# A change to a kernel

A Trainium2 kernel in raw Bass. Each change is traced through the code before it is run; then its result is given, and at the end why.

## The inputs

From the reference program:

~~~python
kernel_name = 'mk_gnn_resnorm_d1_gnn_r64_60270e'
_drawn_inputs = setup_inputs
def setup_inputs(seed: int=0):
    np.random.seed(seed)
    _w = jnp.asarray
    def _rec_inputs():
        import jax
        import jax.numpy as jnp
        _gk = jax.random.key(seed)
        x = -0.000202 + 1 * jax.random.normal(jax.random.fold_in(_gk, 1), (50000, 128), jnp.float32)
        src = jax.random.randint(jax.random.fold_in(_gk, 2), (12500,), 0, 50000, jnp.int32)
        dst = jnp.minimum((50000 * jax.random.uniform(jax.random.fold_in(_gk, 3), (12500,)) ** 2.0).astype(jnp.int32), 49999)
        _o = jnp.argsort(dst, stable=True)
        src = src[_o]
        dst = dst[_o]
        edge_attr_128 = -5.16925e-05 + 1.00005 * jax.random.normal(jax.random.fold_in(_gk, 11), (12500, 128), jnp.float32)
        return (x, src, dst, edge_attr_128)
    x, src, dst, edge_attr_128 = _rec_inputs()
    def _L0_gnn_setup():
        import jax, jax.numpy as jnp
        import numpy as np
        N_NODES = 50000
        N_EDGES = 12500
        X_DIM = 128
        HID = 128
        IN_CH = X_DIM + HID
        OUT_CH = 128
        key = jax.random.key(seed)
        ks = jax.random.split(key, 10)
        x = jax.random.normal(ks[0], (N_NODES, X_DIM), dtype=jnp.float32)
        edge_index = jax.random.randint(ks[1], (2, N_EDGES), 0, N_NODES, dtype=jnp.int64)
        edge_attr = jax.random.normal(ks[2], (N_EDGES, HID), dtype=jnp.float32)
        def lin(k, fan_in, fan_out):
            k1, k2 = jax.random.split(k)
            bound = 1.0 / np.sqrt(fan_in)
            W = jax.random.uniform(k1, (fan_in, fan_out), minval=-bound, maxval=bound, dtype=jnp.float32)
            b = jax.random.uniform(k2, (fan_out,), minval=-bound, maxval=bound, dtype=jnp.float32)
            return (W, b)
        W0, b0 = lin(ks[3], IN_CH, HID)
        W2, b2 = lin(ks[4], HID, HID)
        W3, b3 = lin(ks[5], HID, OUT_CH)
        return {'x': x, 'edge_index': edge_index, 'edge_attr': edge_attr, 'W0': W0, 'b0': b0, 'W2': W2, 'b2': b2, 'W3': W3, 'b3': b3}
    _L0_gnn_all = _L0_gnn_setup()
    _L0_gnn_in = {k: v for k, v in _L0_gnn_all.items() if k in ('W0', 'b0', 'W2', 'b2', 'W3', 'b3')}
    del _L0_gnn_all
    return {'x': x, 'src': src, 'dst': dst, 'edge_attr_128': edge_attr_128, 'L0_gnn_W0': _L0_gnn_in['W0'], 'L0_gnn_b0': _L0_gnn_in['b0'], 'L0_gnn_W2': _L0_gnn_in['W2'], 'L0_gnn_b2': _L0_gnn_in['b2'], 'L0_gnn_W3': _L0_gnn_in['W3'], 'L0_gnn_b3': _L0_gnn_in['b3']}
def setup_inputs(seed=0):
    import zlib
    import numpy as np
    out = dict(_drawn_inputs(seed))
    spreads = {}
    factors = {'L0_gnn_b0': 5.114}
    for name, (base, spread) in spreads.items():
        noise = np.random.default_rng([zlib.crc32(name.encode()), seed]).standard_normal(out[name].shape)
        drawn = base * np.exp(spread * noise) if base else spread * noise
        out[name] = jnp.asarray(drawn.astype(out[name].dtype))
    for name, factor in factors.items():
        out[name] = (out[name] * factor).astype(out[name].dtype)
    return out
~~~

## The kernel

This version passes the check below. Parts that the changes do not touch are left out, as marked.

~~~python
from contextlib import ExitStack
import concourse.bass as bass
from concourse import mybir
ALU = mybir.AluOpType
ACT = mybir.ActivationFunctionType
AX_X = mybir.AxisListType.X
F32 = mybir.dt.float32
BF16 = mybir.dt.bfloat16
I32 = mybir.dt.int32
P = 128
J = 4
EPS = 1e-5
# ... lines 13 to 17 left out
PAD = 2.0 ** 127
def gnn_resnorm(nc, x, src, attr, W0, b0, W2, b2, W3, b3, x_items, pairs, word_rows, key_rows, out):
    N, F = x.shape
    E = src.shape[0]
    EP = 125
    EC = E // EP
    assert F == P and E == EP * EC and EC % J == 0 and EC <= P
    assert N <= KEY_MASK and N < SKIP and E <= 2 ** ID_BITS and E < P * P
    ROWS = J * P
    COLS = J * EP
    ND = -(-N // ROWS)
    NE = EC // J
    WORD_ROWS = -(-E // P)
    ROW_BITS = 9
    assert ROWS == 1 << ROW_BITS
# ... lines 33 to 38 stand in the diff
        ITEMS.append(("edge", g))
        if g < NE - 1:
            ITEMS += [("dense", len(ITEMS) - g - 1 + n) for n in range(DENSE_BETWEEN)]
    LAST = len(ITEMS)
    ITEMS.append(("last", 0))
    NI = len(ITEMS)
    DENSE_AT = [c for c in range(NI) if ITEMS[c][0] == "dense"]
    EDGE_AT = [c for c in range(NI) if ITEMS[c][0] == "edge"]
    assert [ITEMS[c][1] for c in DENSE_AT] == list(range(ND)) and [ITEMS[c][1] for c in EDGE_AT] == list(range(NE))
    LOG = 7
    def distances(k, low, high):
        return [1 << b for b in reversed(range(k)) if low <= b < high]
    first = sum(([("flip", k - 1, 0)] * (k > 1) + [("compare", k, d) for d in distances(k, 0, LOG)]
                 for k in range(1, LOG + 1)), [])
    GROUPS = [first[n:n + 7] for n in range(0, len(first), 7)]
    TURNED_FROM = len(GROUPS)
# ... lines 55 to 60 left out
    NET_AT = [1]
    for group in GROUPS:
        NET_AT.append((NET_AT[-1] + len(group)) % 2)
    SORT_AT = 1
    KEY_AT = SORT_AT + len(GROUPS)
    PAIR_X = {2 + 3 * g // 2: g for g in range(NE)}
    PAIR_ATTR = {2 + g: g for g in range(NE)}
    SUM_LEAD = 1
    SUMS = {EDGE_AT[g] - SUM_LEAD: g for g in range(NE)}
    END_AT = max(SUMS) + 2
    STEPS_END = NI + 5
    FUSED_FROM = 3
    assert max(PAIR_X) + 4 < min(SUMS) and KEY_AT + 5 < min(SUMS) and END_AT <= LAST
    with ExitStack() as ctx:
        def sb(name, shape, dt=F32):
            return ctx.enter_context(nc.sbuf_tensor(name, shape, dt))
        def psum(name):
# ... lines 78 to 88 stand in the diff
        w3 = sb("w3", [P, P])
        w3c = sb("w3c", [P, P])
        b_in = sb("b_in", [P, 3])
        w3_sum = sb("w3_sum", [P, 1])
        w3_mean = sb("w3_mean", [P, 1])
        minus_one = sb("minus_one", [P, 1])
        bias_x = sb("bias_x", [P, 1])
        bias1 = sb("bias1", [P, 1])
        neg_bias1 = sb("neg_bias1", [P, 1])
        bias2 = sb("bias2", [P, 1])
        neg_bias2 = sb("neg_bias2", [P, 1])
        bias_rest = sb("bias_rest", [P, 2])
        bias_low = sb("bias_low", [P, 2], BF16)
        bias_parts = sb("bias_parts", [P, 2, 3])
        bias_rows = sb("bias_rows", [P, 2, P], BF16)
        ones_row = sb("ones_row", [P, J * P], BF16)
        eps = sb("eps", [P, 1])
        diff_i = sb("diff_i", [P, P], I32)
        diff = sb("diff", [P, P])
        prow_i = sb("prow_i", [P, 1], I32)
        prow_f = sb("prow_f", [P, 1])
        ident = sb("ident", [P, P])
        center = sb("center", [P, P])
        zeros = sb("zeros", [P, P])
        next_row = sb("next_row", [P, P])
        first_row = sb("first_row", [P, P])
        last_row = sb("last_row", [P, P])
        word_i = sb("word_i", [P, P], I32)
        edge_id = sb("edge_id", [P, EC], I32)
        word_half = sb("word_half", [P, P], I32)
        word_gray = sb("word_gray", [P, P], I32)
        flips = sb("flips", [P, LOG + 2, P], I32)
        src_i = sb("src_i", [P, EC], I32)
        src_high = sb("src_high", [P, EC], I32)
        net = sb("net", [P, 2, P])
        words = sb("words", [P, EP])
        keyA_i = sb("keyA_i", [P, EP], I32)
        keyA = sb("keyA", [P, EP])
        key_i = sb("key_i", [P, EC], I32)
        key = sb("key", [P, EC])
        edge_i = sb("edge_i", [P, EC], I32)
        dup = sb("dup", [P, 3, EP])
        target = sb("target", [P, EP])
        target_i = sb("target_i", [P, EC], I32)
        end_next = sb("end_next", [P, 1])
        end_before = sb("end_before", [P, 1])
        end_dup = sb("end_dup", [P, 1])
        end_target = sb("end_target", [P, 1])
        end_i = sb("end_i", [P, 2], I32)
        firsts = sb("firsts", [P, EC])
        ends = sb("ends", [P, EC])
        goes_on = sb("goes_on", [P, EC])
        stops = sb("stops", [P, EC])
        end_mask = sb("end_mask", [P, EC])
        keyB = sb("keyB", [P, SLOTS, COLS])
        same = sb("same", [P, 2 * J, EP])
        x_early = sb("x_early", [P, SLOTS, J, P])
        pair_edge = sb("pair_edge", [P, EC, 2 * P])
        dense_need = sb("dense_need", [P, NE], I32)
        x_end = sb("x_end", [P, P])
        sumT = sb("sumT", [P, SUM_SLOTS, COLS])
        end_parts = sb("end_parts", [P, EC, 2])
        tails = sb("tails", [P, EC])
        lastT = sb("lastT", [P, EC])
        last_sum = sb("last_sum", [P, P])
        end_sumT = sb("end_sumT", [P, EC])
        x_sb = sb("x_sb", [P, SLOTS, J * P])
        xT = sb("xT", [P, SLOTS, J * P])
        e1 = sb("e1", [P, 2, J * P])
        e2 = sb("e2", [P, 2, J * P])
# ... lines 159 to 166 stand in the diff
        weights_loaded = sem("weights_loaded")
        src_loaded = sem("src_loaded")
        consts_made = sem("consts_made")
        dve_chain = sem("dve_chain")
        setup_mm = sem("setup_mm")
        b3_ready = sem("b3_ready")
        biases_ready = sem("biases_ready")
        net_done = sem("net_done")
        net_turned = sem("net_turned")
        keyA_ready = sem("keyA_ready")
        keys_stored = sem("keys_stored")
        key_ready = sem("key_ready")
        edge_ready = sem("edge_ready")
        words_stored = sem("words_stored")
        words_loaded = sem("words_loaded")
        words_turned = sem("words_turned")
        key_mm = sem("key_mm")
        target_known = sem("target_known")
        target_turned = sem("target_turned")
        target_ready = sem("target_ready")
        ends_ready = sem("ends_ready")
        same_ready = sem("same_ready")
        same_free = sem("same_free")
        sum_ready = sem("sum_ready")
        parts_ready = sem("parts_ready")
        last_ready = sem("last_ready")
        last_turned = sem("last_turned")
        last_sum_ready = sem("last_sum_ready")
        end_sum_mm = sem("end_sum_mm")
        end_sum_ready = sem("end_sum_ready")
        x_end_loaded = sem("x_end_loaded")
        turn_ready = sem("turn_ready")
        xT_ready = sem("xT_ready")
# ... lines 200 to 209 left out
        log_ready = sem("log_ready")
        seed_ready = sem("seed_ready")
        newton_step = sem("newton_step")
        rstd_ready = sem("rstd_ready")
        o_ready = sem("o_ready")
# ... lines 215 to 224 left out
        def at_least(eng, semaphore, value):
            if value > 0:
                eng.wait_ge(semaphore, value)
        def got(g):
            return 16 * J * (g // SLOTS + 1)
        def is_dense(c):
            return ITEMS[c][0] == "dense"
        def item_in(c):
            return 0 <= c < NI
        def blocks(c):
            return 1 if c == LAST else J
        def rows(c):
            return P if is_dense(c) else EC if c == LAST else EP
# ... lines 238 to 251 left out
        def _(sp):
# ... lines 253 to 262 left out
            def load(d):
                if d >= SLOTS:
                    sp.wait_ge(xT_ready, DENSE_AT[d - SLOTS] + 1)
                sp.dma_start(x_sb[:, d % SLOTS, :], x_items[d * P:(d + 1) * P, :]).then_inc(x_loaded[d % SLOTS], 16)
            def store(d):
                sp.wait_ge(o_ready, DENSE_AT[d] + 1)
# ... lines 269 to 280 left out
                last = min(E, ROWS * (g + 1))
                sp.dma_start(pairs[ROWS * g:last, P:2 * P], attr[ROWS * g:last, :]).then_inc(attr_paired, 16)
            def load_keys(g):
                k = g % SLOTS
                at_least(sp, same_ready, J * (g - SLOTS + 1))
                sp.dma_start(keyB[:, k, :],
                             key_rows[g * COLS:g * COLS + COLS].rearrange("(a e) -> a e", a=1).to_broadcast([P, COLS]))\
                    .then_inc(keyB_loaded[k], 16)
            for c in range(AHEAD):
                load(c)
            for c in range(STEPS_END):
                if c == KEY_AT:
                    sp.wait_ge(net_done, DONE[-1])
                    sp.dma_start(word_rows.rearrange("(c e) -> c e", e=P), net[0:WORD_ROWS, NET_AT[-1], :]).then_inc(words_stored, 16)
                    sp.wait_ge(words_stored, 16)
# ... lines 296 to 303 stand in the diff
                if c in PAIR_ATTR:
                    pair_attr(PAIR_ATTR[c])
                if c in PAIR_X:
                    pair_x(PAIR_X[c])
                if c == KEY_AT + 2:
                    sp.wait_ge(keyA_ready, 1)
                    sp.dma_start(key_rows.rearrange("(c e) -> c e", e=EP), keyA[0:EC, :]).then_inc(keys_stored, 16)
                if c == KEY_AT + 4:
                    sp.wait_ge(keys_stored, 16)
                    for g in range(SLOTS):
                        load_keys(g)
                if c in SUMS and SUMS[c] + SLOTS < NE:
                    load_keys(SUMS[c] + SLOTS)
            confirm(ND - 2)
            confirm(ND - 1)
        @block.gpsimd
        def _(pool):
# ... lines 321 to 325 left out
            def fetch_x(g):
                k = g % SLOTS
                at_least(pool, x_paired[k], 16 * (g // SLOTS))
# ... lines 329 to 333 left out
            def gather(g):
# ... lines 335 to 337 left out
                for c in range(J * g, J * g + J):
                    nc.gpsimd.indirect_dma_start(
                        out=pair_edge[0:EP, c, :], out_offset=None, in_=pairs[:, :],
                        in_offset=bass.IndirectOffsetOnAxis(ap=edge_i[0:EP, c:c + 1], axis=0),
                    ).then_inc(pair_got[k], 16)
            def scatter_out(g):
                need = pool.value_load(dense_need[0:1, g:g + 1], min_val=2, max_val=ND)
                pool.wait_ge(o_ready, EDGE_AT[g] + 1)
                pool.wait_ge(dense_out, need)
                pool.sem_inc(scatter_on, 1)
                for c in range(J * g, J * g + J):
                    nc.gpsimd.indirect_dma_start(
                        out=out[:, :], out_offset=bass.IndirectOffsetOnAxis(ap=target_i[0:EP, c:c + 1], axis=0),
                        in_=pair_edge[0:EP, c, 0:P], in_offset=None, bounds_check=N - 1, oob_is_err=False,
# ... lines 352 to 361 left out
            pool.wait_ge(ends_ready, 1)
# ... lines 363 to 366 left out
            pool.wait_ge(target_ready, 1)
# ... lines 368 to 370 left out
            pool.wait_ge(o_ready, LAST + 1)
            nc.gpsimd.indirect_dma_start(
                out=out[:, :], out_offset=bass.IndirectOffsetOnAxis(ap=end_i[0:EC, 1:2], axis=0),
                in_=x_end[0:EC, :], in_offset=None, bounds_check=N - 1, oob_is_err=False,
            ).then_inc(scattered, 16)
            pool.wait_ge(scattered, 16 * (EC + 1))
        @block.tensor
        def _(pe):
            T = nc.tensor
            def small_products():
                pe.wait_ge(weights_loaded, 16 * 7)
                pe.wait_ge(b3_ready, 1)
                T.matmul(l1_ps[0][:, 0:1], w2[:], minus_one[:], start=True, stop=True)
                T.matmul(l2_ps[0][:, 0:1], center[:], b_in[:, 2:3], start=True, stop=False)
                T.matmul(l2_ps[0][:, 0:1], w3c[:], minus_one[:], start=False, stop=True).then_inc(setup_mm, 1)
                pe.wait_ge(b3_ready, 2)
                T.matmul(z_ps[0][:, 0:1], w0x[:], bias_x[:], start=True, stop=True).then_inc(setup_mm, 1)
# ... lines 388 to 412 stand in the diff
                        if half == 0:
                            pe.wait_ge(pair_got[g % SLOTS], got(g))
                            at_least(pe, sum_ready, g)
# ... lines 416 to 432 stand in the diff
            def layer1(s, c):
                n = cols(c)
                pe.wait_ge(xT_ready, c + 1)
                at_least(pe, h1_ready, c - 1)
                ps = l1_ps[c % 2][:, 0:n]
                alone = is_dense(c) and not fused(s, 1)
                mm = T.matmul(ps, w0x[:], xT[:, c % SLOTS, 0:n], start=True, stop=alone)
                if alone:
                    mm.then_inc(l1_ready, 1)
                elif is_dense(c):
                    add_bias(ps, 0, n, l1_ready)
                elif c == LAST:
                    pe.wait_ge(end_sum_ready, 1)
                    T.matmul(ps, w0e[:], end_sumT[:, :], start=False, stop=True).then_inc(l1_ready, 1)
                else:
                    g = ITEMS[c][1]
                    pe.wait_ge(sum_ready, g + 1)
                    T.matmul(ps, w0e[:], sumT[:, g % SUM_SLOTS, 0:n], start=False, stop=True).then_inc(l1_ready, 1)
            def turn(c):
                q = rows(c)
                if c == LAST:
# ... lines 454 to 465 stand in the diff
                pe.wait_ge(h1_ready, c + 1)
                at_least(pe, h2_ready, c - 1)
                mm = T.matmul(l2_ps[c % 2][:, 0:n], w2[:], h1[:, c % 2, 0:n], start=True, stop=not fused(s, 2))
                if fused(s, 2):
                    add_bias(l2_ps[c % 2][:, 0:n], 1, n, l2_ready)
                else:
                    mm.then_inc(l2_ready, 1)
# ... lines 473 to 481 stand in the diff
            small_products()
            for c in range(STEPS_END):
                if c == FUSED_FROM:
                    pe.wait_ge(biases_ready, 3)
                if c == END_AT:
                    end_sums()
                parts = []
                if item_in(c - 1):
                    parts.append(lambda: layer1(c, c - 1))
                if item_in(c) and not is_dense(c):
                    parts.append(lambda: turn(c))
                if item_in(c - 2):
                    parts.append(lambda: layer2(c, c - 2))
                if item_in(c - 3):
# ... lines 496 to 499 left out
                elif SORT_AT + TURNED_FROM <= c < KEY_AT:
                    beside = [lambda: None, lambda: turn_net(c - SORT_AT - TURNED_FROM)]
                elif c == KEY_AT + 1:
                    beside = [lambda: None, lambda: None, turn_words]
                elif c == KEY_AT + 2:
                    beside = [lambda: None, lambda: None, row_keys]
                elif c == KEY_AT + 3:
                    beside = [lambda: None, lambda: None, turn_target]
                elif c in SUMS:
                    beside = sums(SUMS[c])
                run(parts, beside)
        @block.scalar
        def _(act):
            A = nc.scalar
            def copy_sums(g):
                n = COLS
# ... lines 516 to 522 stand in the diff
                    d = ITEMS[c][1]
                    act.wait_ge(x_loaded[d % SLOTS], 16 * (d // SLOTS + 1))
# ... lines 525 to 531 stand in the diff
                n = cols(c)
                act.wait_ge(ready, c + 1)
                at_least(act, free, c - 1)
                A.activation(e[:, c % 2, 0:n], ps[:, 0:n], ACT.Exp, bias=bias[:, 0:1]).then_inc(done, 1)
            def squares(c):
# ... lines 537 to 552 stand in the diff
                parts = []
                if item_in(c - 1):
                    parts.append(lambda: exp(c - 1, l1_ps[(c - 1) % 2], l1_ready, minus_one if fused(c, 1) and is_dense(c - 1) else bias1, e1,
                                             h1_ready, exp1_ready))
                if item_in(c):
                    parts.append(lambda: turned(c))
                if item_in(c - 2):
                    parts.append(lambda: exp(c - 2, l2_ps[c % 2], l2_ready, minus_one if fused(c, 2) else bias2, e2,
                                             h2_ready, exp2_ready))
                if c in SUMS:
                    parts.append(lambda: copy_sums(SUMS[c]))
                if item_in(c - 3):
                    parts.append(lambda: squares(c - 3))
                run(parts, [])
        @block.vector
        def _(dve):
            chain = [0]
            def link(ins):
                chain[0] += 1
                ins.then_inc(dve_chain, 1)
                dve.wait_ge(dve_chain, chain[0])
            V = nc.vector
            def constants():
                V.memset(zeros[:], 0.0)
                V.memset(minus_one[:], -1.0)
                V.memset(eps[:], EPS)
                V.memset(ones_row[:], 1.0)
                V.memset(net[:, 0, :], PAD)
# ... lines 581 to 583 left out
                link(V.tensor_copy(diff[:], diff_i[:]))
                V.tensor_scalar(ident[:], diff[:], 0.0, None, ALU.is_equal)
                link(V.tensor_scalar(center[:], diff[:], 0.0, -1.0 / P, ALU.is_equal, ALU.add))
            def row_constants():
                V.tensor_scalar(next_row[:], diff[:], 1.0, None, ALU.is_equal)
                V.tensor_scalar(first_row[:], zeros[:], prow_f[:, 0:1], 0.0, ALU.add, ALU.is_equal)
                V.tensor_scalar(last_row[:], zeros[:], prow_f[:, 0:1], float(EP - 1), ALU.add, ALU.is_equal)
            def biases():
                dve.wait_ge(weights_loaded, 16 * 7)
                link(V.reduce_sum(w3_sum[:], w3[:], AX_X))
                link(V.tensor_scalar(w3_mean[:], w3_sum[:], 1.0 / P, None, ALU.mult))
                V.tensor_scalar(w3c[:], w3[:], w3_mean[:, 0:1], None, ALU.subtract).then_inc(b3_ready, 1)
                dve.wait_ge(setup_mm, 1)
                V.tensor_copy(bias_x[:], l2_ps[0][:, 0:1]).then_inc(b3_ready, 1)
                link(V.tensor_scalar(bias2[:], l1_ps[0][:, 0:1], b_in[:, 1:2], None, ALU.add))
                V.tensor_scalar(neg_bias2[:], bias2[:], -1.0, None, ALU.mult)
                dve.wait_ge(setup_mm, 2)
                link(V.tensor_tensor(bias1[:], b_in[:, 0:1], z_ps[0][:, 0:1], ALU.subtract))
                V.tensor_scalar(neg_bias1[:], bias1[:], -1.0, None, ALU.mult).then_inc(biases_ready, 1)
            def split_biases():
                V.tensor_scalar(bias_rest[:, 0:1], bias1[:], 1.0, None, ALU.add)
                link(V.tensor_scalar(bias_rest[:, 1:2], bias2[:], 1.0, None, ALU.add))
                for part in range(3):
                    link(V.tensor_copy(bias_low[:], bias_rest[:]))
                    if part < 2:
                        link(V.tensor_copy(bias_parts[:, :, part], bias_low[:]))
                        link(V.tensor_tensor(bias_rest[:], bias_rest[:], bias_parts[:, :, part], ALU.subtract))
                    else:
# ... lines 612 to 619 stand in the diff
                V.tensor_scalar(flips[:, LOG, :], word_i[:], LOG - 1, SIGN, ALU.logical_shift_right, ALU.logical_shift_left)
                V.tensor_scalar(flips[:, LOG + 1, :], word_i[:], 1, SIGN, ALU.logical_shift_right, ALU.logical_shift_left)
                V.tensor_scalar(edge_id[0:EP, :], edge_id[0:EP, :], TOP, None, ALU.bitwise_or)
                dve.wait_ge(src_loaded, 16)
                link(V.tensor_scalar(src_high[0:EP, :], src_i[0:EP, :], ID_BITS, None, ALU.logical_shift_left))
                V.tensor_tensor(word_gray[:], word_i[:], word_half[:], ALU.bitwise_xor)
                link(V.tensor_tensor(net[0:EP, 0, 0:EC].bitcast(I32), src_high[0:EP, :], edge_id[0:EP, :],
                                     ALU.bitwise_or))
                V.tensor_tensor(net[:, 1, :].bitcast(I32), net[:, 0, :].bitcast(I32), flips[:, LOG + 1, :], ALU.bitwise_xor)\
                    .then_inc(net_done, 1)
                for k in range(LOG):
                    last = V.tensor_scalar(flips[:, k, :], word_gray[:], k, SIGN, ALU.logical_shift_right, ALU.logical_shift_left)
                link(last)
            def sort_group(n):
                half = [NET_AT[n]]
                done = [DONE[n]]
                def one(m):
                    op, k, d = GROUPS[n][m]
                    to = net[:, 1 - half[0], :]
# ... lines 639 to 645 stand in the diff
                    if op == "compare":
                        a, b = (words.rearrange("p (b h d) -> p b h d", h=2, d=d)[:, :, h, :] for h in range(2))
                        low, high = (to.rearrange("p (b h d) -> p b h d", h=2, d=d)[:, :, h, :] for h in range(2))
                        V.tensor_tensor(low, a, b, ALU.min).then_inc(net_done, 1)
                        V.tensor_tensor(high, a, b, ALU.max).then_inc(net_done, 1)
                        done[0] += 2
                    elif op == "flip":
                        mask = flips[:, k if k < LOG else LOG if k == 2 * LOG - 1 else k - LOG, :]
                        V.tensor_tensor(to.bitcast(I32), words.bitcast(I32), mask, ALU.bitwise_xor).then_inc(net_done, 1)
                        done[0] += 1
                    else:
                        V.tensor_copy(to, words).then_inc(net_done, 1)
                        done[0] += 1
                    half[0] = 1 - half[0]
                def some(first, last):
                    def do():
                        for m in range(first, min(last, len(GROUPS[n]))):
                            one(m)
                    return do
# ... lines 665 to 671 stand in the diff
                V.tensor_copy(key[0:EP, :], key_i[0:EP, :]).then_inc(key_ready, 1)
                link(V.tensor_scalar(keyA_i[0:EC, :], words[0:EC, :].bitcast(I32), ID_BITS, KEY_MASK,
                                     ALU.logical_shift_right, ALU.bitwise_and))
                V.tensor_copy(keyA[0:EC, :], keyA_i[0:EC, :]).then_inc(keyA_ready, 1)
                dve.wait_ge(keyA_ready, 1)
                V.tensor_scalar(end_next[0:EC, :], keyA[0:EC, EP - 1:EP], 1.0, None, ALU.add).then_inc(keyA_ready, 1)
                V.tensor_tensor(dup[0:EC, 0, 0:EP - 1], keyA[0:EC, 0:EP - 1], keyA[0:EC, 1:EP], ALU.is_equal)
# ... lines 679 to 685 stand in the diff
                link(V.scalar_tensor_tensor(out=dup[0:EC, 2, :], in0=keyA[0:EC, :], scalar=end_before[0:EC, 0:1],
# ... lines 687 to 695 stand in the diff
                V.tensor_tensor(stops[:, 1:EC], ends[:, 1:EC], ends[:, 0:EC - 1], ALU.not_equal)
                link(V.tensor_scalar(end_mask[0:EC, :], ends[0:EC, :], last_key, None, ALU.is_equal))
                V.tensor_copy(end_i[0:EC, 0:1], last_key)
                V.tensor_tensor(goes_on[:, 1:EC], goes_on[:, 1:EC], stops[:, 1:EC], ALU.mult)
                V.tensor_copy(end_i[0:EC, 1:2], end_target[0:EC, :])
                link(V.tensor_copy(dense_need[0:1, :], ends[0:1, J - 1:EC:J]))
                link(V.tensor_scalar(dense_need[0:1, :], dense_need[0:1, :], ROW_BITS, None, ALU.logical_shift_right))
# ... lines 703 to 709 stand in the diff
                        c = J * g + j
                        if j == 0:
                            dve.wait_ge(keyB_loaded[g % SLOTS], 16 * (g // SLOTS + 1))
                        at_least(dve, same_free, c + 1 - 2 * J)
                        V.tensor_scalar(same[0:EP, c % (2 * J), :], keyB[0:EP, g % SLOTS, EP * j:EP * j + EP],
                                        key[0:EP, c:c + 1], None, ALU.is_equal).then_inc(same_ready, 1)
                    return do
                return [one(j) for j in range(J)]
            def keep_parts(g):
                dve.wait_ge(sum_ready, g + 1)
                spans = sumT[:, g % SUM_SLOTS, :].rearrange("p (j q) -> p j q", q=EP)
                V.tensor_copy(end_parts[:, J * g:J * g + J, :], spans[:, :, 0:EP:EP - 1]).then_inc(parts_ready, 1)
            def end_sums():
                dve.wait_ge(parts_ready, NE)
                V.tensor_copy(lastT[:, EC - 1:EC], end_parts[:, EC - 1:EC, 1])
# ... lines 725 to 733 stand in the diff
                if add_first:
                    at_least(dve, used, c - 1)
                    V.scalar_tensor_tensor(out=h[:, c % 2, 0:n], in0=e[:, c % 2, 0:n], scalar=1.0, in1=ps[:, 0:n],
                                           op0=ALU.min, op1=ALU.max).then_inc(done, 1)
                    return
                mins[min_ready] = mins.get(min_ready, 0) + 1
                V.tensor_scalar(e[:, c % 2, 0:n], e[:, c % 2, 0:n], 1.0, bias[:, 0:1], ALU.min, ALU.add).then_inc(min_ready, 1)
                dve.wait_ge(min_ready, mins[min_ready])
                at_least(dve, used, c - 1)
                V.scalar_tensor_tensor(out=h[:, c % 2, 0:n], in0=ps[:, 0:n], scalar=neg_bias[:, 0:1],
                                       in1=e[:, c % 2, 0:n], op0=ALU.max, op1=ALU.add).then_inc(done, 1)
            mins = {}
# ... lines 746 to 756 stand in the diff
                V.scalar_tensor_tensor(out=rstd[0:q, c % 2, 0:b], in0=t, scalar=1.5, in1=y, op0=ALU.add, op1=ALU.mult)\
                    .then_inc(rstd_ready, 1)
            def normalise(c):
                q = rows(c)
                b = blocks(c)
                kind, n = ITEMS[c]
                dve.wait_ge(rstd_ready, c + 1)
                if kind == "dense":
                    at_least(dve, stored[n % SLOTS], 16 * (n // SLOTS))
                    rows_out = o_sb[:, n % SLOTS, :].rearrange("p (j f) -> p j f", j=J)
                elif kind == "edge":
# ... lines 768 to 774 stand in the diff
            biases()
            pack()
            split_biases()
            row_constants()
            for c in range(STEPS_END):
                if c == END_AT:
                    end_sums()
                def first_layer():
                    if item_in(c - 1):
                        elu(fused(c, 1) and is_dense(c - 1), c - 1, l1_ps[(c - 1) % 2], bias1, neg_bias1, e1, exp1_ready, min1_ready, h1,
                            l2_ready, h1_ready)
                def second_layer():
# ... lines 787 to 797 stand in the diff
                if SORT_AT <= c < KEY_AT:
                    beside = sort_group(c - SORT_AT)
                elif c == KEY_AT + 1:
                    beside = [lambda: None, lambda: None, lambda: None, sorted_keys]
                elif c == KEY_AT + 2:
                    beside = [lambda: None, lambda: None, lambda: None, targets]
                elif c == KEY_AT + 3:
                    beside = [lambda: None, lambda: None, lambda: None, keep_target]
                elif c + 1 in SUMS:
                    beside = masks(SUMS[c + 1])
                run([scale, first_layer, output, second_layer], beside)
                if c in SUMS:
                    keep_parts(SUMS[c])
_INS = ['x', 'src', 'edge_attr_128', 'L0_gnn_W0', 'L0_gnn_b0', 'L0_gnn_W2', 'L0_gnn_b2', 'L0_gnn_W3', 'L0_gnn_b3']
def kernel(**inputs):
# ... lines 813 to 824 left out
    turned = _np.concatenate([x_in[n:n + J * P].reshape(P, J, P).transpose(2, 1, 0).reshape(P, J * P) for n in starts])
    arrays["x_items_dram"] = _np.ascontiguousarray(turned)
    x_items = nc.dram_tensor("x_items_dram", turned.shape, _mybir.dt.from_np(turned.dtype), kind="ExternalInput").ap()
# ... lines 828 to 835 left out
~~~

## The check

Each version is built for the chip and then run in the instruction-level simulator with its race detector on. The run must end, and the outputs must be finite and agree with the reference within bounds. A version can fail by a data race, a semaphore race, a deadlock, NaN or inf, wrong values, a read of memory that it has not written, or a refusal by the build. The simulator fills memory that was never written with NaN and refuses most reads of bytes that still belong to an earlier tile.

## Change 1, to the kernel above

~~~diff
--- before.py
+++ after.py
@@ -33,6 +33,7 @@
     SLOTS = 4
     SUM_SLOTS = 5
     AHEAD = 3
+    Z = 3
     DENSE_BETWEEN = 2
     ITEMS = [("dense", d) for d in range(ND - DENSE_BETWEEN * (NE - 1))]
     for g in range(NE):
@@ -78,11 +79,10 @@
             return ctx.enter_context(nc.psum_tensor(name, [P, J * P], F32))
         def sem(name):
             return ctx.enter_context(nc.semaphore(name))
-        turn_ps = psum("turn_ps")
+        side_ps = psum("side_ps")
         l1_ps = [psum(f"l1_ps{k}") for k in range(2)]
         l2_ps = [psum(f"l2_ps{k}") for k in range(2)]
-        z_ps = [psum(f"z_ps{k}") for k in range(2)]
-        sum_ps = psum("sum_ps")
+        z_ps = [psum(f"z_ps{k}") for k in range(Z)]
         w0x = sb("w0x", [P, P])
         w0e = sb("w0e", [P, P])
         w2 = sb("w2", [P, P])
@@ -159,8 +159,8 @@
         h1 = sb("h1", [P, 2, J * P])
         h2 = sb("h2", [P, 2, J * P])
         sq = sb("sq", [P, J, P])
-        ssq = sb("ssq", [P, 2, J])
-        seed = sb("seed", [P, 2, J])
+        ssq = sb("ssq", [P, Z, J])
+        seed = sb("seed", [P, Z, J])
         newton = sb("newton", [P, 2, J])
         rstd = sb("rstd", [P, 2, J])
         o_sb = sb("o_sb", [P, SLOTS, J * P])
@@ -296,8 +296,8 @@
                     sp.dma_start(words[0:EC, :], word_rows[0:E].rearrange("(c e) -> c e", e=EP)).then_inc(words_loaded, 16)
                 if item_in(c) and is_dense(c) and ITEMS[c][1] + AHEAD < ND:
                     load(ITEMS[c][1] + AHEAD)
-                if item_in(c - 4) and is_dense(c - 4):
-                    d = ITEMS[c - 4][1]
+                if item_in(c - 5) and is_dense(c - 5):
+                    d = ITEMS[c - 5][1]
                     store(d)
                     if d >= 2:
                         confirm(d - 2)
@@ -388,25 +388,25 @@
             def turn_biases():
                 pe.wait_ge(biases_ready, 2)
                 for k in range(2):
-                    mm = T.transpose(sum_ps[0:3, k * P:(k + 1) * P], bias_parts[:, k, :], ident[:])
+                    mm = T.transpose(z_ps[2][0:3, k * P:(k + 1) * P], bias_parts[:, k, :], ident[:])
                 mm.then_inc(setup_mm, 1)
             def turn_net(n):
                 pe.wait_ge(net_done, DONE[TURNED_FROM + n])
-                T.transpose(turn_ps[:, (n % 2) * P:(n % 2 + 1) * P], net[:, NET_AT[TURNED_FROM + n], :], ident[:])\
+                T.transpose(side_ps[:, (n % 2) * P:(n % 2 + 1) * P], net[:, NET_AT[TURNED_FROM + n], :], ident[:])\
                     .then_inc(net_turned, 1)
             def turn_words():
                 pe.wait_ge(words_loaded, 16)
-                T.transpose(turn_ps[0:EP, P:P + EC], words[0:EC, :], ident[0:EC, 0:EC]).then_inc(words_turned, 1)
+                T.transpose(side_ps[0:EP, P:P + EC], words[0:EC, :], ident[0:EC, 0:EC]).then_inc(words_turned, 1)
             def row_keys():
                 pe.wait_ge(keyA_ready, 2)
-                T.matmul(turn_ps[0:EC, 3 * P:3 * P + 1], next_row[0:EC, 0:EC], end_next[0:EC, :], start=True, stop=True)\
-                    .then_inc(key_mm, 1)
+                T.matmul(side_ps[0:EC, 3 * P:3 * P + 1], next_row[0:EC, 0:EC], end_next[0:EC, :], start=True, stop=True)
                 pe.wait_ge(key_ready, 1)
-                T.matmul(sum_ps[:, 0:EC], first_row[0:EP, :], key[0:EP, :], start=True, stop=True)
-                T.matmul(sum_ps[:, P:P + EC], last_row[0:EP, :], key[0:EP, :], start=True, stop=True).then_inc(key_mm, 1)
+                T.matmul(side_ps[:, 0:EC], first_row[0:EP, :], key[0:EP, :], start=True, stop=True)
+                T.matmul(side_ps[:, P:P + EC], last_row[0:EP, :], key[0:EP, :], start=True, stop=True).then_inc(key_mm, 1)
             def turn_target():
                 pe.wait_ge(target_known, 1)
-                T.transpose(turn_ps[0:EP, 2 * P:2 * P + EC], target[0:EC, :], ident[0:EC, 0:EC]).then_inc(target_turned, 1)
+                pe.wait_ge(ends_ready, 1)
+                T.transpose(side_ps[0:EP, 2 * P:2 * P + EC], target[0:EC, :], ident[0:EC, 0:EC]).then_inc(target_turned, 1)
             def sums(g):
                 def some(half):
                     def do():
@@ -416,17 +416,20 @@
                         for j in range(2 * half, 2 * half + 2):
                             c = J * g + j
                             pe.wait_ge(same_ready, c + 1)
-                            T.matmul(sum_ps[:, j * EP:(j + 1) * EP], pair_edge[0:EP, c, P:2 * P], same[0:EP, c % (2 * J), :],
+                            T.matmul(side_ps[:, j * EP:(j + 1) * EP], pair_edge[0:EP, c, P:2 * P], same[0:EP, c % (2 * J), :],
                                      start=True, stop=True).then_inc(same_free, 1)
                     return do
                 if g == 0:
-                    pe.wait_ge(ends_ready, 1)
+                    pe.wait_ge(target_ready, 1)
+                else:
+                    pe.wait_ge(xT_ready, EDGE_AT[g - 1] + 1)
                 return [some(0), some(1)]
             def end_sums():
                 pe.wait_ge(last_ready, 1)
-                T.transpose(sum_ps[0:EC, 0:P], lastT[:], ident[:]).then_inc(last_turned, 1)
+                pe.wait_ge(xT_ready, EDGE_AT[-1] + 1)
+                T.transpose(side_ps[0:EC, 0:P], lastT[:], ident[:]).then_inc(last_turned, 1)
                 pe.wait_ge(last_sum_ready, 1)
-                T.matmul(sum_ps[:, P:P + EC], last_sum[0:EC, :], end_mask[0:EC, :], start=True, stop=True)\
+                T.matmul(side_ps[:, P:P + EC], last_sum[0:EC, :], end_mask[0:EC, :], start=True, stop=True)\
                     .then_inc(end_sum_mm, 1)
             def add_bias(ps, k, n, done):
                 T.matmul(ps, bias_rows[0:3, k, :], ones_row[0:3, 0:n], start=False, stop=True).then_inc(done, 1)
@@ -454,12 +457,13 @@
                     pe.wait_ge(x_end_loaded, 16)
                 else:
                     pe.wait_ge(pair_got[ITEMS[c][1] % SLOTS], got(ITEMS[c][1]))
-                if c == EDGE_AT[0]:
-                    pe.wait_ge(target_ready, 1)
-                at_least(pe, xT_ready, c)
+                if c == LAST:
+                    pe.wait_ge(end_sum_ready, 1)
+                else:
+                    pe.wait_ge(sum_ready, ITEMS[c][1] + 1)
                 for j in range(blocks(c)):
                     rows_in = x_end[0:q, :] if c == LAST else pair_edge[0:q, J * ITEMS[c][1] + j, 0:P]
-                    mm = T.transpose(turn_ps[:, j * q:(j + 1) * q], rows_in, ident[0:q, 0:q])
+                    mm = T.transpose(side_ps[:, j * q:(j + 1) * q], rows_in, ident[0:q, 0:q])
                 mm.then_inc(turn_ready, 1)
             def layer2(s, c):
                 n = cols(c)
@@ -473,9 +477,9 @@
             def layer3(c):
                 q = rows(c)
                 pe.wait_ge(h2_ready, c + 1)
-                at_least(pe, o_ready, c - 1)
+                at_least(pe, o_ready, c - Z + 1)
                 for j in range(blocks(c)):
-                    z = z_ps[c % 2][0:q, j * P:(j + 1) * P]
+                    z = z_ps[c % Z][0:q, j * P:(j + 1) * P]
                     T.matmul(z, xT[:, c % SLOTS, j * q:(j + 1) * q], center[:], start=True, stop=False)
                     mm = T.matmul(z, h2[:, c % 2, j * q:(j + 1) * q], w3c[:], start=False, stop=True)
                 mm.then_inc(z_ready, 1)
@@ -516,7 +520,7 @@
                 act.wait_ge(same_free, J * (g + 1))
                 at_least(act, l1_ready, EDGE_AT[g - SUM_SLOTS] + 1 if g >= SUM_SLOTS else 0)
                 at_least(act, parts_ready, g - SUM_SLOTS + 1)
-                A.copy(sumT[:, g % SUM_SLOTS, 0:n], sum_ps[:, 0:n]).then_inc(sum_ready, 1)
+                A.copy(sumT[:, g % SUM_SLOTS, 0:n], side_ps[:, 0:n]).then_inc(sum_ready, 1)
             def turned(c):
                 n = cols(c)
                 if is_dense(c):
@@ -525,7 +529,7 @@
                     turned_x = x_sb[:, d % SLOTS, :]
                 else:
                     act.wait_ge(turn_ready, NE + 1 if c == LAST else ITEMS[c][1] + 1)
-                    turned_x = turn_ps[:, 0:n]
+                    turned_x = side_ps[:, 0:n]
                 at_least(act, z_ready, c - SLOTS + 1)
                 A.activation(xT[:, c % SLOTS, 0:n], turned_x, ACT.Identity, bias=bias_x[:, 0:1]).then_inc(xT_ready, 1)
             def exp(c, ps, ready, bias, e, free, done):
@@ -537,16 +541,16 @@
                 q = rows(c)
                 b = blocks(c)
                 act.wait_ge(z_ready, c + 1)
-                at_least(act, rstd_ready, c - 1)
+                at_least(act, rstd_ready, c - Z + 1)
                 at_least(act, ssq_ready, c)
                 for j in range(b):
-                    t = A.activation(sq[0:q, j, :], z_ps[c % 2][0:q, j * P:(j + 1) * P], ACT.Square,
-                                     scale=float(P) ** -0.5, accum_out=ssq[0:q, c % 2, j:j + 1])
+                    t = A.activation(sq[0:q, j, :], z_ps[c % Z][0:q, j * P:(j + 1) * P], ACT.Square,
+                                     scale=float(P) ** -0.5, accum_out=ssq[0:q, c % Z, j:j + 1])
                 t.then_inc(ssq_ready, 1)
                 act.wait_ge(ssq_ready, c + 1)
-                A.activation(seed[0:q, c % 2, 0:b], ssq[0:q, c % 2, 0:b], ACT.Ln, bias=eps[0:q, 0:1]).then_inc(log_ready, 1)
+                A.activation(seed[0:q, c % Z, 0:b], ssq[0:q, c % Z, 0:b], ACT.Ln, bias=eps[0:q, 0:1]).then_inc(log_ready, 1)
                 act.wait_ge(log_ready, c + 1)
-                A.activation(seed[0:q, c % 2, 0:b], seed[0:q, c % 2, 0:b], ACT.Exp, scale=-0.5).then_inc(seed_ready, 1)
+                A.activation(seed[0:q, c % Z, 0:b], seed[0:q, c % Z, 0:b], ACT.Exp, scale=-0.5).then_inc(seed_ready, 1)
             A.preload_act_table_set("natural_log_exp_and_others")
             act.wait_ge(biases_ready, 1)
             for c in range(STEPS_END):
@@ -612,8 +616,8 @@
                         V.tensor_copy(bias_parts[:, :, part], bias_low[:]).then_inc(biases_ready, 1)
             def keep_biases():
                 dve.wait_ge(setup_mm, 3)
-                V.tensor_copy(bias_rows[0:3, 0, :], sum_ps[0:3, 0:P])
-                V.tensor_copy(bias_rows[0:3, 1, :], sum_ps[0:3, P:2 * P]).then_inc(biases_ready, 1)
+                V.tensor_copy(bias_rows[0:3, 0, :], z_ps[2][0:3, 0:P])
+                V.tensor_copy(bias_rows[0:3, 1, :], z_ps[2][0:3, P:2 * P]).then_inc(biases_ready, 1)
             def pack():
                 dve.wait_ge(consts_made, 4)
                 V.tensor_scalar(word_half[:], word_i[:], 1, None, ALU.logical_shift_right)
@@ -639,7 +643,7 @@
                     if m == 0 and n >= TURNED_FROM:
                         t = n - TURNED_FROM
                         dve.wait_ge(net_turned, t + 1)
-                        words = turn_ps[:, (t % 2) * P:(t % 2 + 1) * P]
+                        words = side_ps[:, (t % 2) * P:(t % 2 + 1) * P]
                     else:
                         dve.wait_ge(net_done, done[0])
                         words = net[:, half[0], :]
@@ -665,7 +669,7 @@
                 return [some(0, 2), some(2, 4), some(4, 6), some(6, 8)]
             def sorted_keys():
                 dve.wait_ge(words_turned, 1)
-                turned = turn_ps[0:EP, P:P + EC].bitcast(I32)
+                turned = side_ps[0:EP, P:P + EC].bitcast(I32)
                 V.tensor_scalar(edge_i[0:EP, :], turned, 2 ** ID_BITS - 1, None, ALU.bitwise_and)
                 link(V.tensor_scalar(key_i[0:EP, :], turned, ID_BITS, KEY_MASK, ALU.logical_shift_right, ALU.bitwise_and))
                 dve.sem_inc(edge_ready, 1)
@@ -679,7 +683,7 @@
             def targets():
                 last_key = keyA[0:EC, EP - 1:EP]
                 dve.wait_ge(key_mm, 1)
-                link(V.tensor_scalar(end_before[0:EC, :], turn_ps[0:EC, 3 * P:3 * P + 1], -1.0, None, ALU.add))
+                link(V.tensor_scalar(end_before[0:EC, :], side_ps[0:EC, 3 * P:3 * P + 1], -1.0, None, ALU.add))
                 link(V.scalar_tensor_tensor(out=dup[0:EC, 1, :], in0=keyA[0:EC, :], scalar=last_key, in1=dup[0:EC, 0, :],
                                             op0=ALU.is_equal, op1=ALU.max))
                 V.tensor_tensor(end_dup[0:EC, :], end_before[0:EC, :], last_key, ALU.is_equal)
@@ -687,9 +691,8 @@
                                             in1=dup[0:EC, 1, :], op0=ALU.is_equal, op1=ALU.max))
                 V.scalar_tensor_tensor(out=target[0:EC, :], in0=dup[0:EC, 2, :], scalar=SKIP, in1=keyA[0:EC, :],
                                        op0=ALU.mult, op1=ALU.add).then_inc(target_known, 1)
-                dve.wait_ge(key_mm, 2)
-                V.tensor_copy(firsts[:], sum_ps[:, 0:EC])
-                link(V.tensor_copy(ends[:], sum_ps[:, P:P + EC]))
+                V.tensor_copy(firsts[:], side_ps[:, 0:EC])
+                link(V.tensor_copy(ends[:], side_ps[:, P:P + EC]))
                 V.scalar_tensor_tensor(out=end_target[0:EC, :], in0=end_dup[0:EC, :], scalar=SKIP, in1=last_key,
                                        op0=ALU.mult, op1=ALU.add)
                 V.tensor_tensor(goes_on[:, 1:EC], firsts[:, 1:EC], ends[:, 0:EC - 1], ALU.is_equal)
@@ -703,7 +706,7 @@
                 V.tensor_scalar(dense_need[0:1, :], dense_need[0:1, :], 2, ND, ALU.add, ALU.min).then_inc(ends_ready, 1)
             def keep_target():
                 dve.wait_ge(target_turned, 1)
-                V.tensor_copy(target_i[0:EP, :], turn_ps[0:EP, 2 * P:2 * P + EC]).then_inc(target_ready, 1)
+                V.tensor_copy(target_i[0:EP, :], side_ps[0:EP, 2 * P:2 * P + EC]).then_inc(target_ready, 1)
             def masks(g):
                 def one(j):
                     def do():
@@ -725,9 +728,9 @@
                 link(V.tensor_tensor(tails[:, 1:EC], end_parts[:, 1:EC, 0], goes_on[:, 1:EC], ALU.mult))
                 V.tensor_tensor(lastT[:, 0:EC - 1], end_parts[:, 0:EC - 1, 1], tails[:, 1:EC], ALU.add).then_inc(last_ready, 1)
                 dve.wait_ge(last_turned, 1)
-                V.tensor_copy(last_sum[0:EC, :], sum_ps[0:EC, 0:P]).then_inc(last_sum_ready, 1)
+                V.tensor_copy(last_sum[0:EC, :], side_ps[0:EC, 0:P]).then_inc(last_sum_ready, 1)
                 dve.wait_ge(end_sum_mm, 1)
-                V.tensor_copy(end_sumT[:], sum_ps[:, P:P + EC]).then_inc(end_sum_ready, 1)
+                V.tensor_copy(end_sumT[:], side_ps[:, P:P + EC]).then_inc(end_sum_ready, 1)
             def elu(add_first, c, ps, bias, neg_bias, e, exp_ready, min_ready, h, used, done):
                 n = cols(c)
                 dve.wait_ge(exp_ready, c + 1)
@@ -746,11 +749,11 @@
             def root(c):
                 q = rows(c)
                 b = blocks(c)
-                y, t = seed[0:q, c % 2, 0:b], newton[0:q, c % 2, 0:b]
+                y, t = seed[0:q, c % Z, 0:b], newton[0:q, c % 2, 0:b]
                 dve.wait_ge(seed_ready, c + 1)
                 V.scalar_tensor_tensor(out=t, in0=y, scalar=-0.5, in1=y, op0=ALU.mult, op1=ALU.mult).then_inc(newton_step, 1)
                 dve.wait_ge(newton_step, 2 * c + 1)
-                V.scalar_tensor_tensor(out=t, in0=ssq[0:q, c % 2, 0:b], scalar=EPS, in1=t, op0=ALU.add, op1=ALU.mult)\
+                V.scalar_tensor_tensor(out=t, in0=ssq[0:q, c % Z, 0:b], scalar=EPS, in1=t, op0=ALU.add, op1=ALU.mult)\
                     .then_inc(newton_step, 1)
                 dve.wait_ge(newton_step, 2 * c + 2)
                 at_least(dve, o_ready, c - 1)
@@ -768,7 +771,7 @@
                     rows_out = pair_edge[0:EP, J * n:J * n + J, 0:P]
                 else:
                     rows_out = x_end[0:EC, :].rearrange("p (j f) -> p j f", j=1)
-                V.tensor_tensor(rows_out, z_ps[c % 2][0:q, 0:b * P].rearrange("p (j f) -> p j f", j=b),
+                V.tensor_tensor(rows_out, z_ps[c % Z][0:q, 0:b * P].rearrange("p (j f) -> p j f", j=b),
                                 rstd[0:q, c % 2, 0:b].rearrange("p (j a) -> p j a", a=1).to_broadcast([q, b, P]),
                                 ALU.mult).then_inc(o_ready, 1)
             constants()
@@ -787,11 +790,11 @@
                     if item_in(c - 2):
                         elu(fused(c, 2), c - 2, l2_ps[c % 2], bias2, neg_bias2, e2, exp2_ready, min2_ready, h2, z_ready, h2_ready)
                 def scale():
-                    if item_in(c - 4):
-                        root(c - 4)
+                    if item_in(c - 5):
+                        root(c - 5)
                 def output():
-                    if item_in(c - 4):
-                        normalise(c - 4)
+                    if item_in(c - 5):
+                        normalise(c - 5)
                 beside = []
                 if c == 1:
                     keep_biases()
~~~

### Trace

1. The hunks in order:
 - `Z = 3` is added.
 - PSUM: `turn_ps` and `sum_ps` merge into `side_ps`, and `z_ps` goes from two tensors to `Z`.
 - `ssq` and `seed` go to three slots.
 - SP stores item `c - 5` instead of `c - 4`.
 - `turn_biases`/`keep_biases` move to `z_ps[2]`.
 - `turn_net`, `turn_words`, `row_keys`, `turn_target`, `sums`, `end_sums`, `turn`, `copy_sums`, `turned` and their DVE readers move to `side_ps`.
 - `key_mm` is incremented once instead of twice.
 - `turn_target` waits `ends_ready`. `sums` waits `target_ready` or `xT_ready`. `end_sums` waits `xT_ready`. `turn` drops its `xT_ready` and `target_ready` waits and gains `sum_ready` or `end_sum_ready`.
 - `layer3`, `squares`, `root` and `normalise` index by `c % Z`, with waits at `c - Z + 1`.
 - DVE runs `root` and `normalise` for `c - 5`.

2. Space and constants. Each PSUM tensor is `[P, J * P]` F32, 512 × 4 = 2048 B, one bank. The count is 1 + 2 + 2 + 3 = 8, which is all eight banks and the same total as before (1 + 2 + 2 + 2 + 1). SBUF grows by 2 × 4 × 4 = 32 B per partition. With N = 50000 and E = 12500: EC = 100, NE = 25, ND = 98. There are 98 − 48 = 50 leading dense items, `EDGE_AT[g]` = 50 + 3g, LAST = 123, NI = 124, SUMS at 49 + 3g, END_AT = 123.

3. Does the loop still reach the last item with `c - 5`? `STEPS_END = NI + 5` = 129, so the last c is 128 and 128 − 5 = 123 = LAST. It fits exactly. The last dense item, 121, is stored at SP step 126, and `confirm(ND - 2)` and `confirm(ND - 1)` follow the loop.

4. The z ring. `layer3(c)` writes `z_ps[c % 3]` after `o_ready >= c - 2`.
 - Item 3 waits for 1, so `normalise(0)` has finished with bank 0. Item 60 waits for 58, so `normalise(57)` is done. Item 123 waits for 121, so `normalise(120)` is done.
 - The ACT readers of the old item precede its seed, hence `rstd_ready`, hence `o_ready`. So neither ACT nor DVE is in that bank when PE enters it.
 - Within one item, ACT `squares` waits `z_ready`, and DVE reads z only after `rstd_ready >= c + 1`.

5. Slots of `ssq` and `seed`. `squares(c)` waits `rstd_ready >= c - 2`, that is `root(c - 3)`. Its final instruction reads `y` from `seed`, and its middle one, awaited through `newton_step`, reads `ssq`. Both slots are free. `newton` and `rstd` keep two slots: `rstd` is guarded by `at_least(dve, o_ready, c - 1)`, and `newton`, written and read only by DVE, by the `newton_step` waits within an item and, across items, by the wait `rstd_ready >= c - 1` in `normalise(c - 2)`.

6. Is `z_ps[2]` still holding biases when item 2 arrives? PE writes it in `turn_biases`, DVE reads it in `keep_biases` and raises `biases_ready` to 3. PE waits for 3 at c == 3, while `layer3(2)` runs at step 5. `z_ps[0]` carries the setup product, and its DVE read precedes `biases_ready` in the same queue, so item 0 at step 3 is covered by the same wait.

7. `side_ps` in the sort phase. The Trainium skill's PSUM page makes any two engines in one bank and quadrant a collision even at disjoint columns, so every hand-over counts.
 - `turn_net(n + 1)` waits `net_done` past the group whose first instruction read the previous transpose.
 - `turn_words` waits a load that follows `DONE[-1]`.
 - `row_keys` waits `keyA_ready` 2, raised after DVE's `edge_i` and the linked `key_i` have read `turned`.

8. `key_mm` now rises once, on the third matmul, and DVE waits 1. Could the first product, in column 3P, be unfinished? The Trainium skill's TensorE page says MATMULs start and complete in program order, so it is finished. All three are in before `end_before` is read, and PE writes nothing until `turn_target`. `target_known` alone would be too early there, because DVE afterwards copies `firsts` and `ends` out of the same bank. The added `pe.wait_ge(ends_ready, 1)` comes after `link(V.tensor_copy(ends[:], ...))`, so that collision is shut out. DVE needs nothing more from PE to reach `ends_ready`, so there is no cycle.

9. `sums(0)` at step 49 waits `target_ready` 1, raised by the copy that read `side_ps[0:EP, 2P:...]`. The assertion `KEY_AT + 5 < min(SUMS)` puts that copy in an earlier step. The old `ends_ready` wait is not lost, since `turn_target` holds it earlier on PE.

10. Alternation in the main loop, g = 0:
 - Step 49: PE writes four blocks and `same_free` reaches 4. ACT's `copy_sums(0)` waits 4, reads, and sets `sum_ready` 1.
 - Step 50: `turn(50)` waits `sum_ready` 1, writes 4 × 125 = 500 columns, and `turn_ready` becomes 1. ACT reads and `xT_ready` becomes 51.
 - Step 52: `sums(1)` waits `xT_ready` 51 before writing.
 Middle, g = 12: `turn(86)` waits 13, and `sums(13)` at step 88 waits `xT_ready` 87. Last, g = 24: `sums(24)` at step 121 waits 120, and `turn(122)` waits `sum_ready` 25. DVE reads only `sumT` here, never this bank. Each product is a single `start=True, stop=True`, so clearing bits harms no open group.

11. The tail. `end_sums` on PE at step 123 waits `last_ready` and `xT_ready` 123, given by `turned(122)` on ACT at step 122. DVE copies `last_sum`, then PE writes, then DVE copies `end_sumT` and raises `end_sum_ready`. `turn(LAST)` waits for that before writing. No two engines overlap.

12. Does the tighter hand-over close a cycle?
 - `turn(c)` at PE step c needs `copy_sums` from ACT step c − 1, which needs PE sums of step c − 1. `copy_sums` precedes `squares` in ACT's list.
 - `layer3(i)` at step i + 3 needs `normalise(i - 3)` from DVE step i + 2. That sits behind `elu(i + 1)`, served by PE and ACT step i + 2.
 - `squares(i)` needs `root(i - 3)`, DVE step i + 2.
 - `elu(c - 2)` needs `z_ready` of item c − 4, PE step c − 1.
 - `end_sums` on DVE at step 123 meets PE's at the start of the same step, with both needing only earlier steps.
 All dependencies point backwards.

13. SP and pool. `o_sb` has four slots. `normalise` of dense n runs at `DENSE_AT[n]` + 5, and the store of n − 4 is due at `DENSE_AT[n - 4]` + 5, at least four steps earlier. SP's load for item c + 3 is held only by stores up to item c − 6, from DVE step c − 1. The pool's exact gather and scatter interleaving is left out. For g up to 22, `normalise(EDGE_AT[g])` at step 55 + 3g now stands behind `elu(54 + 3g)`, a dense item, which needs gather g + 1. The former order, behind `elu(53 + 3g)`, needed gather g + 1 too, so for those g no later gather is drawn in by the printed list order.

14. Weighing. No fault stands. The riskiest new access is the single `side_ps` bank passed between PE, ACT and DVE, with `turn_target` against the `firsts`/`ends` copies its sharpest point. That is closed by `pe.wait_ge(ends_ready, 1)`, and the loop by `pe.wait_ge(sum_ready, ...)` and `pe.wait_ge(xT_ready, EDGE_AT[g - 1] + 1)`. The residual doubt is the pool order and `run`, both unprinted. The forecast is a pass.

Verdict before the run: it passes the check (chance of passing: 90 in 100).

### Result

The version passed the check. It also gave the right result on a Trainium2 chip.

## Why change 1 passed

A near version failed with a data race:

~~~text
PsumBankConflict: PSUM bank conflict (core 0): DVE READ(side_ps) and the earlier PE WRITE(side_ps) both use PSUM bank 0, partitions 0-31, and nothing orders them: the earlier instruction is PE instruction #261 and engine DVE is only synchronized with PE instructions through #259.
Prior Instruction I-2442 :  PE Matmult out=[dt.float32@side_ps_set+128:[[512, 128], [1, 100]]] in=[dt.float32@key_set:[[100, 125], [1, 100]], dt.float32@last_row_set:[[128, 125], [1, 128]]] start_tensor_calc=True stop_tensor_calc=True tile_size=(128, 128) tile_position=(0, 0)  update:S[key_mm]++1
[cut]
~~~

From that version to this one:

~~~diff
--- before.py
+++ after.py
@@ -400,6 +400,5 @@
             def row_keys():
                 pe.wait_ge(keyA_ready, 2)
-                T.matmul(side_ps[0:EC, 3 * P:3 * P + 1], next_row[0:EC, 0:EC], end_next[0:EC, :], start=True, stop=True)\
-                    .then_inc(key_mm, 1)
+                T.matmul(side_ps[0:EC, 3 * P:3 * P + 1], next_row[0:EC, 0:EC], end_next[0:EC, :], start=True, stop=True)
                 pe.wait_ge(key_ready, 1)
                 T.matmul(side_ps[:, 0:EC], first_row[0:EP, :], key[0:EP, :], start=True, stop=True)
@@ -693,5 +692,4 @@
                 V.scalar_tensor_tensor(out=target[0:EC, :], in0=dup[0:EC, 2, :], scalar=SKIP, in1=keyA[0:EC, :],
                                        op0=ALU.mult, op1=ALU.add).then_inc(target_known, 1)
-                dve.wait_ge(key_mm, 2)
                 V.tensor_copy(firsts[:], side_ps[:, 0:EC])
                 link(V.tensor_copy(ends[:], side_ps[:, P:P + EC]))
~~~

Change 1 puts the key products, the sums and the edge transposes into one bank, `side_ps`, where `turn_ps` and `sum_ps` had been separate. The easiest break is in `row_keys`: three PE products write that bank, and DVE's `targets` reads the first as `end_before`. If DVE is released after the first product, PE may still be writing `first_row` and `last_row` results at other columns of the same bank and quadrants.

Here `.then_inc(key_mm, 1)` stands only on the third matmul, so `dve.wait_ge(key_mm, 1)` before the `end_before` read covers all three. The Trainium skill states that matmuls complete in program order, and that two engines in one bank and quadrant collide even at disjoint columns.

The near version kept an increment on the first product and a second wait, `dve.wait_ge(key_mm, 2)`, only before `firsts`. Its message names a DVE read of `side_ps` against PE instruction #261, the `last_row` product at `side_ps_set+128`, with DVE synchronized only through #259, which is likely the first product. The DVE read is not named; the `end_before` read is likely. In the old kernel the same early wait was harmless because the later products went to `sum_ps`, another bank.

The second hand-over is closed by `pe.wait_ge(ends_ready, 1)` in `turn_target`.

The trace in hindsight. The forecast was right. Step 8 decided it: the single `key_mm` increment on the last product, then `ends_ready` before `turn_target`. Step 13's "at least four steps earlier" is true: `normalise` of dense n and the store of n − 4 are both five steps after their items, so the distance is `DENSE_AT[n]` − `DENSE_AT[n - 4]`, which is 4 among the leading items, 5 where the edges begin and 6 once they interleave with two dense items each. Its "SP's load for item c + 3 is held only by stores up to item c − 6" is false in at least three places: `load` also waits on `xT_ready` for the item whose slot it refills, an earlier item, SP's other waits ahead of it, such as `net_done` at `KEY_AT`, hold it too, and from item 47 on the dense number + 3 is item c + 4 or c + 5. The conclusion stands. Step 13's pool order rested on left-out lines; the pass settles that doubt for the simulator, and the chip run gave the right result.

To carry over. When PSUM tensors are merged into one bank, check that each reader's wait covers every write by another engine to that bank then in flight, not only the write whose columns it reads.
